# A change to a kernel

A Trainium2 kernel in Tile. Each change is traced through the code before it is run; then its result is given, and at the end why.

## The inputs

From the reference program:

~~~python
kernel_name = 'mk_gps_d2_gnn_r32_340c74'
~~~

The reference program's inputs, by name, type and shape:

~~~text
x: float32 [3125, 256]
src: int32 [50000]
dst: int32 [50000]
edge_attr_2: float32 [50000, 2]
edge_weight: float32 [50000]
L0_gnn_weight: float32 [256, 256]
L0_gnn_bias: float32 [256]
L0_mix_t: float32 [4]
L0_mix_w_qkv: float32 [256, 384]
L0_mix_mem_kv: float32 [2, 4, 32, 4]
L0_mix_w_out: float32 [128, 256]
L0_mix_b_out: float32 [256]
L0_mix_g_out: float32 [256]
L0_mix_g_pre: float32 [256]
L0_ffn_Wr: float32 [256, 8]
L0_ffn_W1s: float32 [256, 1024]
L0_ffn_b1s: float32 [1024]
L0_ffn_W2s: float32 [1024, 256]
L0_ffn_b2s: float32 [256]
L0_ffn_W1p: float32 [8, 256, 1024]
L0_ffn_b1p: float32 [8, 1024]
L0_ffn_W2p: float32 [8, 1024, 256]
L0_ffn_b2p: float32 [8, 256]
L1_gnn_W_forward: float32 [64, 256]
L1_gnn_W_reverse: float32 [64, 256]
L1_gnn_attn_forward: float32 [1, 4, 64]
L1_mix_Wqkv: float32 [1536, 256]
L1_mix_Wout: float32 [256, 512]
L1_mix_bout: float32 [256]
L1_ffn_W_gat: float32 [256, 16]
L1_ffn_att_src: float32 [4, 4]
L1_ffn_att_dst: float32 [4, 4]
L1_ffn_b_gat: float32 [16]
L1_ffn_ln_gamma: float32 [16]
L1_ffn_ln_beta: float32 [16]
L1_ffn_W1: float32 [4, 256, 512]
L1_ffn_b1: float32 [4, 512]
L1_ffn_W2: float32 [4, 512, 256]
L1_ffn_b2: float32 [4, 256]
L1_ffn_edge_index: int32 [2, 32768]
~~~

## The kernel

This version passes the check below. Parts that the changes do not touch are left out, as marked.

~~~python
from contextlib import ExitStack
import concourse.bass as bass
import concourse.tile as tile
from concourse import mybir
from concourse.masks import make_identity
# ... lines 6 to 11 stand in the diff
PSUM = bass.MemoryType.PSUM
DRAM = bass.MemoryType.DRAM
N = 3125
D = 256
P = 125
NT = 25
CHUNKS = ((0, 4), (4, 4), (8, 4), (12, 4), (16, 3), (19, 3), (22, 3))
E = 50000
NJ = 391
LAST = E - 127 * NJ
GROUP = 8
TABLES = 4
# ... lines 24 to 29 stand in the diff
def gather(nc, out, table, idx):
    nc.gpsimd.indirect_dma_start(
        out=out, out_offset=None, in_=table,
        in_offset=bass.IndirectOffsetOnAxis(ap=idx, axis=0))
def scatter(nc, table, idx, rows, add=False):
    kw = {"compute_op": OP.add} if add else {}
    return nc.gpsimd.indirect_dma_start(
        out=table, out_offset=bass.IndirectOffsetOnAxis(ap=idx, axis=0),
        in_=rows, in_offset=None, **kw)
# ... lines 39 to 45 stand in the diff
        self.const = ctx.enter_context(tc.tile_pool(name="const", bufs=1))
        self.dram = ctx.enter_context(tc.tile_pool(name="dram", bufs=1, space=DRAM))
# ... lines 48 to 55 stand in the diff
        nc.gpsimd.memset(self.below, 1.0)
        nc.gpsimd.affine_select(out=self.below, in_=self.below, compare_op=OP.is_gt, fill=0.0,
                                base=0, pattern=[[-1, 128]], channel_multiplier=1)
        self.spare = c.tile([128, 1], F32, name="spare")
        nc.gpsimd.iota(self.spare, pattern=[[0, 1]], base=N, channel_multiplier=1,
                       allow_small_or_imprecise_dtypes=True)
        self.eps = c.tile([128, 1], F32, name="eps")
# ... lines 63 to 66 left out
        total = sum(n for _, n in names)
        self.cols = c.tile([128, total], F32, name="cols")
        self.col_at = {}
        with self.tc.tile_pool(name="c_s", bufs=1) as sp, \
                self.tc.tile_pool(name="c_p", bufs=1, space=PSUM) as pp:
            st = sp.tile([total, 128], F32, name="c_st")
            r = 0
            for name, n in names:
                v = a[name]
                flat = bass.AP(tensor=v.tensor, offset=v.offset, ap=[[128, n], [1, 128]])
                nc.sync.dma_start(st[r:r + n, :], flat)
                self.col_at[name] = r
                r += n
# ... lines 80 to 85 stand in the diff
    def bcast(self, pool, name, parts=P):
        v = self.a[name]
        t = pool.tile([parts, v.size()], F32, name="b_" + name)
        self.nc.sync.dma_start(t, row_bcast(v, parts))
        return t
    def layernorm(self, pool, psum, tag, xT, xn=None):
        nc = self.nc
        st = pool.tile([P, NT, 6], F32, name="ln_st" + tag)
        mv = pool.tile([P, NT, 2], F32, name="ln_mv" + tag)
        rs = pool.tile([P, NT], F32, name="ln_rs" + tag)
        for t0, n in CHUNKS:
            s = slice(t0, t0 + n)
            for t in range(t0, t0 + n):
                nc.vector.bn_stats(st[:, t, :], self.x[:, t, :])
                nc.vector.bn_aggr(mv[:, t, :], st[:, t, :])
            nc.scalar.activation(rs[:, s], mv[:, s, 1], AF.Sqrt, bias=self.eps[:P])
            nc.vector.reciprocal(rs[:, s], rs[:, s])
            if xn is not None:
                row = xn[:, s, :]
            else:
                row = pool.tile([P, 4, D], F32, name="ln_row" + tag, bufs=2)
            for i in range(n):
                t = t0 + i
                nc.vector.tensor_scalar(row[:, i, :], self.x[:, t, :], mv[:, t, 0:1], rs[:, t:t + 1],
                                        op0=OP.subtract, op1=OP.mult)
            for k in range(2):
                pt = psum.tile([128, 4, P], F32, name="ln_pt")
                for i in range(n):
                    nc.tensor.transpose(pt[:, i, :], row[:, i, k * 128:(k + 1) * 128],
                                        self.ident[:P, :P])
                nc.scalar.copy(xT[:, k, t0 * P:(t0 + n) * P],
                               pt[:, :n, :].rearrange("p a b -> p (a b)"))
    def token_matmul(self, out, xT, t, w):
        for k in range(2):
            self.nc.tensor.matmul(out, xT[:, k, t * P:(t + 1) * P], w[:, k, :],
                                  start=(k == 0), stop=(k == 1))
    def edge_column(self, pool, ap, dtype, name, width=1):
        nc = self.nc
        t = pool.tile([128, NJ, width], dtype, name=name)
        nc.vector.memset(t, 0)
        head = bass.AP(tensor=ap.tensor, offset=ap.offset, ap=[[NJ * width, 127], [1, NJ * width]])
        tail = bass.AP(tensor=ap.tensor, offset=ap.offset + 127 * NJ * width,
                       ap=[[LAST * width, 1], [1, LAST * width]])
        nc.sync.dma_start(t[:127].rearrange("p j w -> p (j w)"), head)
        nc.sync.dma_start(t[127:128, :LAST, :].rearrange("p j w -> p (j w)"), tail)
        return t if width > 1 else t.rearrange("p j w -> p (j w)")
    def same_target(self, pool, psum, ps_name, idx_f, j0, n, weight=None, room=GROUP):
# ... lines 133 to 135 left out
        for i0 in range(0, n, 4):
            m = min(4, n - i0)
            pt = psum.tile([128, 4, 128], F32, name=ps_name)
            for i in range(m):
                j = j0 + i0 + i
                nc.tensor.transpose(pt[:, i, :], idx_f[:, j:j + 1].to_broadcast([128, 128]), self.ident)
            for i in range(m):
                j = j0 + i0 + i
                one = idx_f[:, j:j + 1]
                if weight is None:
                    nc.vector.tensor_scalar(S[:, i0 + i, :], pt[:, i, :], one, None, op0=OP.is_equal)
                else:
                    nc.vector.tensor_scalar(S[:, i0 + i, :], pt[:, i, :], one, weight[:, j:j + 1],
                                            op0=OP.is_equal, op1=OP.mult)
                junk = pool.tile([128, 128], F32, name="junk", bufs=2)
                nc.vector.scalar_tensor_tensor(junk, pt[:, i, :], one, self.below,
                                               op0=OP.is_equal, op1=OP.mult,
                                               accum_out=cnt[:, i0 + i:i0 + i + 1])
        nc.vector.tensor_scalar(cnt[:, :n], cnt[:, :n], 1.0, None, op0=OP.min)
        off = pool.tile([128, room], F32, name="off", bufs=2)
        nc.vector.scalar_tensor_tensor(off[:, :n], idx_f[:, j0:j0 + n], self.spare, cnt[:, :n],
                                       op0=OP.subtract, op1=OP.mult)
# ... lines 158 to 234 stand in the diff
            pt = ps_a.tile([128, P], F32, name="ln_pt")
            nc.tensor.transpose(pt, kmx, self.ident[:P, :P])
            kcol = big.tile([128, 2], F32, name="kcol")
            nc.vector.tensor_reduce(kcol[:, 0:1], pt, AX.X, OP.max)
            nc.vector.tensor_reduce(kcol[:, 1:2], mem[:, 0, :], AX.X, OP.max)
            kmax = big.tile([128, 2], F32, name="kmax")
            nc.vector.tensor_tensor(kmax[:, 0:1], kcol[:, 0:1], kcol[:, 1:2], OP.max)
            nc.vector.tensor_scalar(kmax[:, 1:2], kmax[:, 0:1], -1.0, None, op0=OP.mult)
            pt = ps_a.tile([P, 128], F32, name="ln_pt")
            nc.tensor.transpose(pt, kmax[:, 0:1].to_broadcast([128, P]), self.ident)
            kb = big.tile([P, 128], F32, name="kb")
            nc.vector.tensor_copy(kb, pt)
            nc.vector.tensor_sub(k_, k_, kb[:, None, :].to_broadcast([P, NT, 128]))
            nc.scalar.activation(k_, k_, AF.Exp)
            kv_mem = big.tile([128, 2, 4], F32, name="kv_mem")
            nc.scalar.activation(kv_mem[:, 0, :], mem[:, 0, :], AF.Exp, bias=kmax[:, 1:2])
            nc.vector.tensor_copy(kv_mem[:, 1, :], mem[:, 1, :])
            memT = big.tile([4, 2, 128], F32, name="memT")
            for i in range(2):
                pt = ps_a.tile([4, 128], F32, name="ln_pt")
                nc.tensor.transpose(pt, kv_mem[:, i, :], self.ident)
                nc.vector.tensor_copy(memT[:, i, :], pt)
            qh = q.rearrange("p t (h d) -> p t h d", h=4)
            qs = big.tile([P, NT, 4], F32, name="qs")
            nc.vector.tensor_reduce(qs, qh, AX.X, OP.max)
            nc.vector.tensor_sub(qh, qh, qs[:, :, :, None].to_broadcast([P, NT, 4, 32]))
            nc.scalar.activation(q, q, AF.Exp)
            qz = big.tile([P, NT, 4], F32, name="qz")
# ... lines 263 to 268 stand in the diff
                nc.tensor.matmul(pc, v_[:, t, :], k_[:, t, :], start=(t == 0), stop=False)
                nc.tensor.matmul(pd, k_[:, t, :], self.ones[:P], start=(t == 0), stop=False)
            nc.tensor.matmul(pc, memT[:, 1, :], memT[:, 0, :], start=False, stop=True)
            nc.tensor.matmul(pd, memT[:, 0, :], self.ones[:4], start=False, stop=True)
            ctxT = big.tile([128, 128], F32, name="ctxT")
            nc.vector.memset(ctxT, 0.0)
            for h in range(4):
                s = slice(32 * h, 32 * h + 32)
# ... lines 277 to 279 left out
            pm = ps_a.tile([128, D], F32, name="ln_pt")
            nc.tensor.matmul(pm, ctxT, wout, start=True, stop=True)
            cw = big.tile([128, D], F32, name="cw")
            nc.vector.tensor_scalar(cw, pm, den, 32.0 ** -0.5, op0=OP.mult, op1=OP.mult)
            for t0, n in CHUNKS:
                pt = ps_a.tile([128, 4, P], F32, name="ln_pt")
                for i in range(n):
                    nc.tensor.transpose(pt[:, i, :], q[:, t0 + i, :], self.ident[:P, :P])
                qT = ed.tile([128, 4, P], F32, name="qT", bufs=2)
                nc.scalar.copy(qT[:, :n, :], pt[:, :n, :])
                for i in range(n):
                    pm = ps_a.tile([P, D], F32, name="ln_pt")
                    nc.tensor.matmul(pm, qT[:, i, :], cw, start=True, stop=True)
                    nc.vector.tensor_add(ymix[:, t0 + i, :], pm, b_out)
            rn2 = self.inverse_norm(big, ed, ymix, "b")
# ... lines 295 to 309 stand in the diff
        for t in range(NT):
            sq = work.tile([P, D], F32, name="sq", bufs=2)
            nc.scalar.activation(sq, x[:, t, :], AF.Square, accum_out=r[:, t:t + 1])
        nc.scalar.activation(r, r, AF.Sqrt)
        nc.vector.tensor_scalar(r, r, 1e-12, None, op0=OP.max)
        nc.vector.reciprocal(r, r)
        nc.vector.tensor_scalar(r, r, float(D) ** 0.5, None, op0=OP.mult)
        return r
    def top_two(self, pool, v, ne, tag):
# ... lines 319 to 321 left out
        nc.gpsimd.affine_select(out=tie, in_=tie, compare_op=OP.is_gt, fill=0.0, base=0,
                                pattern=[[1, ne], [-1, ne]], channel_multiplier=0)
        mask = pool.tile([P, NT, ne], F32, name="mask" + tag)
        rank = pool.tile([P, NT, ne], F32, name="rank" + tag)
        for t0 in range(0, NT, 5):
            s = slice(t0, t0 + 5)
# ... lines 328 to 330 left out
            other = v[:, s, None, :].to_broadcast(shape)
            own = v[:, s, :, None].to_broadcast(shape)
            nc.vector.tensor_tensor(gt, other, own, OP.is_gt)
            nc.vector.tensor_tensor(eq, other, own, OP.is_equal)
            nc.vector.tensor_mul(eq, eq, tie[:, None, :, :].to_broadcast(shape))
            nc.vector.tensor_add(gt, gt, eq)
            nc.vector.tensor_reduce(rank[:, s, :], gt, AX.X, OP.add)
        nc.vector.tensor_scalar(mask, rank, 2.0, None, op0=OP.is_lt)
        return mask
    def softmax_parts(self, pool, v, ne, tag):
        nc = self.nc
        mx = pool.tile([P, NT], F32, name="sm_mx" + tag)
        nc.vector.tensor_reduce(mx, v, AX.X, OP.max)
        ex = pool.tile([P, NT, ne], F32, name="sm_ex" + tag)
        nc.vector.tensor_sub(ex, v, mx[:, :, None].to_broadcast([P, NT, ne]))
        nc.scalar.activation(ex, ex, AF.Exp)
        return ex
    def normalise(self, pool, v, ne, tag):
        nc = self.nc
        z = pool.tile([P, NT], F32, name="nz" + tag)
        nc.vector.tensor_reduce(z, v, AX.X, OP.add)
        nc.vector.reciprocal(z, z)
        nc.vector.tensor_mul(v, v, z[:, :, None].to_broadcast([P, NT, ne]))
    def unordered(self, group, ins):
        self.tc.declare_no_dep(ins.ins, group=group, reason="rows of their own")
        self.tc.add_to_no_dep_group(group, ins.ins)
    def prepare_slots(self):
        nc = self.nc
# ... lines 359 to 369 stand in the diff
                          self.cols[:, c0:c0 + 64].rearrange("p (e f) -> p e f", e=8))
    def layer0_ffn(self):
        nc, tc, a = self.nc, self.tc, self.a
        NE, FC = 8, 8
        with ExitStack() as c:
            big = c.enter_context(tc.tile_pool(name="f0", bufs=1))
            wp = c.enter_context(tc.tile_pool(name="f0w", bufs=3))
            hp = c.enter_context(tc.tile_pool(name="f0h", bufs=2))
            ps_a = c.enter_context(tc.tile_pool(name="f0pa", bufs=2, space=PSUM))
            ps_h = c.enter_context(tc.tile_pool(name="f0ph", bufs=3, space=PSUM))
            ps_y = c.enter_context(tc.tile_pool(name="f0py", bufs=3, space=PSUM))
# ... lines 381 to 389 left out
            xT = big.tile([128, 2, N], F32, name="xT1")
            rows = big.tile([P, NT, SW], F32, name="rows")
            nc.vector.memset(rows[:, :, 261:SW], 0.0)
            self.layernorm(big, ps_a, "1", xT, rows[:, :, 0:D])
            above = big.tile([128, 128], F32, name="above")
            nc.gpsimd.memset(above, 1.0)
            nc.gpsimd.affine_select(out=above, in_=above, compare_op=OP.is_gt, fill=0.0, base=0,
                                    pattern=[[1, 128]], channel_multiplier=-1)
            full = big.tile([128, 128], F32, name="full")
            nc.vector.memset(full, 1.0)
            lg = big.tile([P, NT, NE], F32, name="lg")
            pl = ps_a.tile([P, NT, NE], F32, name="ln_pt")
            for t in range(NT):
                self.token_matmul(pl[:, t, :], xT, t, wr)
# ... lines 404 to 414 left out
            flat = mask.rearrange("p t e -> p (t e)")
            nc.tensor.matmul(pre.rearrange("p t e -> p (t e)"), above[:P, :P], flat,
                             start=True, stop=True)
            nc.tensor.matmul(tot.rearrange("p t e -> p (t e)"), full[:P, :P], flat,
# ... lines 419 to 422 left out
            zero = big.tile([P, NT], F32, name="zero")
            nc.vector.memset(zero, 0.0)
            for e in range(NE):
                nc.vector.tensor_tensor_scan(run[:, e, :], cnt[:, e, :], zero, 0.0, OP.add, OP.add)
            nbi = big.tile([P, NE], I32, name="nbi")
            nb = big.tile([P, NE], F32, name="nb")
            nc.vector.tensor_scalar(nb, run[:, :, NT - 1], float(BLK - 1), None, op0=OP.add)
# ... lines 430 to 433 left out
            nc.vector.tensor_tensor_scan(end, nb, zero[:, :NE], 0.0, OP.add, OP.add)
            first = big.tile([P, NE], F32, name="first")
            nc.vector.tensor_sub(first, end, nb)
            which = big.tile([1, NBLK, NE], F32, name="which")
            nc.gpsimd.iota(which, pattern=[[1, NBLK], [0, NE]], base=0, channel_multiplier=0,
                           allow_small_or_imprecise_dtypes=True)
            nc.vector.tensor_tensor(which, which, first[:1, None, :].to_broadcast([1, NBLK, NE]), OP.is_ge)
            exf = big.tile([1, NBLK], F32, name="exf")
            nc.vector.tensor_reduce(exf, which[:, :, 1:], AX.X, OP.add)
            exi = big.tile([1, NBLK], I32, name="exi")
            nc.vector.tensor_copy(exi, exf)
            nc.vector.tensor_sub(run, run, cnt)
            nc.vector.scalar_tensor_tensor(run, first[:, :, None].to_broadcast([P, NE, NT]), float(BLK), run,
                                           op0=OP.mult, op1=OP.add)
            val = big.tile([P, NT, NE], F32, name="val")
            nc.vector.scalar_tensor_tensor(val, pre, 1.0, run.rearrange("p e t -> p t e"),
                                           op0=OP.add, op1=OP.add)
            nc.vector.tensor_mul(val, val, mask)
            ab = big.tile([P, 2, NT], F32, name="ab")
            nc.vector.tensor_reduce(ab[:, 0, :], val, AX.X, OP.max)
            nc.vector.tensor_reduce(ab[:, 1, :], val, AX.X, OP.add)
            nc.vector.tensor_sub(ab[:, 1, :], ab[:, 1, :], ab[:, 0, :])
            for i in range(2):
                sel = big.tile([P, NT, NE], F32, name="sel", bufs=2)
                nc.vector.tensor_tensor(sel, val, ab[:, i, :, None].to_broadcast([P, NT, NE]), OP.is_equal)
                nc.vector.tensor_mul(sel, sel, g8)
# ... lines 460 to 466 stand in the diff
            for t in range(NT):
                for i in range(2):
                    self.unordered("slots", scatter(nc, self.slots[:], abi[:, i, t:t + 1], rows[:, t, :]))
            gT = big.tile([NE + 1, N], F32, name="gT")
            for t0, n in CHUNKS:
                pt = ps_a.tile([NE + 1, 4, P], F32, name="ln_pt")
# ... lines 473 to 476 left out
            def hidden(t0, n):
                h = hp.tile([128, FC, 4 * P], F32, name="h")
                for f in range(FC):
                    ph = ps_h.tile([128, 4 * P], F32, name="ph")
                    for k in range(2):
                        nc.tensor.matmul(ph[:, :n * P], w1s[:, k, f * 128:(f + 1) * 128],
                                         xT[:, k, t0 * P:(t0 + n) * P], start=(k == 0), stop=(k == 1))
                    nc.scalar.activation(h[:, f, :n * P], ph[:, :n * P], AF.Gelu,
                                         bias=self.col("L0_ffn_b1s", f))
# ... lines 486 to 489 left out
                    py = ps_y.tile([P, D], F32, name="py")
# ... lines 491 to 496 left out
            for t0, n in CHUNKS:
# ... lines 498 to 501 left out
            base = big.tile([128, BLK // 128], F32, name="slot_no")
            nc.gpsimd.iota(base, pattern=[[128, BLK // 128]], base=0, channel_multiplier=1,
                           allow_small_or_imprecise_dtypes=True)
            SB = BLK // 128
            def block_in(b):
                e = nc.sync.value_load(exi[0:1, b:b + 1], min_val=0, max_val=NE - 1)
# ... lines 508 to 510 left out
                rw_ = wp.tile([128, SB, SW], F32, name="srow")
                nc.sync.dma_start(rw_, self.slots[b * BLK:(b + 1) * BLK, :].rearrange("(i p) w -> p i w", p=128))
                nc.sync.dma_start(w1, a["L0_ffn_W1p"][bass.ds(e, 1)].rearrange("o (k p) f -> p (o k) f", p=128))
                nc.sync.dma_start(w2, a["L0_ffn_W2p"][bass.ds(e, 1)].rearrange("o (c p) m -> p (o c) m", p=128))
                nc.sync.dma_start(b1, self.b1p[bass.ds(e, 1)].rearrange("o p f -> p (o f)"))
                return w1, w2, b1, rw_
            def block_hidden(b, w1, w2, b1, r):
                xs = hp.tile([128, 2, BLK], F32, name="xs")
                pt = ps_a.tile([128, 2, SB, 128], F32, name="ln_pt")
# ... lines 520 to 522 left out
                nc.vector.tensor_copy(xs, pt.rearrange("p k i b -> p k (i b)"))
                h = hp.tile([128, FC, BLK], F32, name="h")
                for f in range(FC):
                    ph = ps_h.tile([128, BLK], F32, name="ph")
                    for k in range(2):
                        nc.tensor.matmul(ph, w1[:, k, f * 128:(f + 1) * 128], xs[:, k, :],
                                         start=(k == 0), stop=(k == 1))
                    nc.scalar.activation(h[:, f, :], ph, AF.Gelu, bias=b1[:, f:f + 1])
                own = hp.tile([128, SB, 4], F32, name="own")
                at, mine = own[:, :, 3], own[:, :, 0:2]
                nc.vector.tensor_scalar(at, base, float(b * BLK), None, op0=OP.add)
                nc.vector.tensor_tensor(mine, r[:, :, D + 2:D + 4],
                                        at[:, :, None].to_broadcast([128, SB, 2]), OP.is_equal)
                gt = hp.tile([128, SB, 2], F32, name="gt")
                nc.vector.tensor_mul(gt, mine, r[:, :, D:D + 2])
                nc.vector.tensor_reduce(own[:, :, 2], gt, AX.X, OP.add)
                to = hp.tile([128, SB, 2], F32, name="to")
                nc.vector.scalar_tensor_tensor(to[:, :, 0], r[:, :, D + 4], -2.0 * N, at,
                                               op0=OP.add, op1=OP.subtract)
                nc.vector.tensor_scalar(to[:, :, 1], to[:, :, 0], float(N), None, op0=OP.add)
                nc.vector.tensor_mul(to, to, mine)
                nc.vector.tensor_reduce(own[:, :, 0], to, AX.X, OP.add)
                toi = hp.tile([128, SB], I32, name="toi")
                nc.vector.scalar_tensor_tensor(toi, at, 2.0 * N, own[:, :, 0], op0=OP.add, op1=OP.add)
                to = toi
                return w2, h, own, to
            def block_out(w2, h, own, to):
                for i in range(SB):
                    py = ps_y.tile([128, D], F32, name="py")
# ... lines 552 to 555 left out
                    nc.vector.tensor_scalar(yo, py, own[:, i, 2:3], None, op0=OP.mult)
                    self.unordered("y2", scatter(nc, self.y2[:], to[:, i:i + 1], yo))
            todo = None
            for b in range(NBLK):
                ins = block_in(b)
                nxt = block_hidden(b, *ins)
# ... lines 562 to 567 left out
            for t0, n in CHUNKS:
                s = slice(t0, t0 + n)
                for i in range(2):
                    r = wp.tile([P, 4, D], F32, name=f"w{i + 1}")
                    nc.sync.dma_start(r[:, :n, :], rows_of(self.y2[i * N:(i + 1) * N])[:, s, :])
                    nc.vector.tensor_add(self.x[:, s, :], self.x[:, s, :], r[:, :n, :])
    def layer1_mix(self):
        nc, tc, a = self.nc, self.tc, self.a
        W, HD = 68, 64
        half = 25 * GROUP
        with ExitStack() as c:
            ed = c.enter_context(tc.tile_pool(name="l1e", bufs=1))
            src = self.edge_column(ed, a["src"], I32, "e_src")
            dst = self.edge_column(ed, a["dst"], I32, "e_dst")
            att = self.edge_column(ed, a["edge_attr_2"], F32, "e_att", 2)
            dst_f = ed.tile([128, NJ], F32, name="e_dstf")
            nc.vector.tensor_copy(dst_f, dst)
            ex = ed.tile([128, NJ, 4], F32, name="e_ex")
            msgs = [ed.tile([128, half, W], F32, name="msgs0"), None]
            tab1 = self.dram.tile([N, 2 * W], F32, name="tab1")
            tabs = [self.dram.tile([N + 128, 260], F32, name=f"acc1_{k}") for k in range(TABLES)]
            gp = c.enter_context(tc.tile_pool(name="l1g", bufs=2))
            def collect(j0, j1):
                m0 = 0 if j0 < half else half
                mt = msgs[0] if j0 < half else msgs[1]
                for j in range(j0, j1, GROUP):
                    n = min(GROUP, j1 - j)
                    g = gp.tile([128, GROUP, 2 * W], F32, name="g1")
                    for i in range(n):
                        gather(nc, g[:, i, :], tab1[:], src[:, j + i:j + i + 1])
                    o = mt[:, j - m0:j - m0 + n, :]
                    d = att[:, j:j + n, :]
                    nc.vector.tensor_mul(o, g[:, :n, :W], d[:, :, 0:1].to_broadcast([128, n, W]))
                    nc.vector.tensor_mul(g[:, :n, W:], g[:, :n, W:],
                                         d[:, :, 1:2].to_broadcast([128, n, W]))
                    nc.vector.tensor_add(o, o, g[:, :n, W:])
            with ExitStack() as m:
                big = m.enter_context(tc.tile_pool(name="l1", bufs=1))
                wk = m.enter_context(tc.tile_pool(name="l1w", bufs=2))
                ps_a = m.enter_context(tc.tile_pool(name="l1pa", bufs=2, space=PSUM))
                ps_k = m.enter_context(tc.tile_pool(name="l1pk", bufs=4, space=PSUM))
                ps_c = m.enter_context(tc.tile_pool(name="l1pc", bufs=1, space=PSUM))
# ... lines 610 to 613 left out
                pt = ps_a.tile([HD, 4], F32, name="ln_pt")
# ... lines 615 to 621 left out
                        pt = ps_a.tile([128, HD], F32, name="ln_pt")
                        nc.tensor.transpose(pt, wk_, self.ident[:HD, :HD])
                        nc.vector.tensor_copy(wcat[:, k, i * W:i * W + HD], pt)
                        pt = ps_a.tile([128, 4], F32, name="ln_pt")
                        nc.tensor.matmul(pt, wk_, attnT, start=True, stop=True)
                        nc.vector.tensor_copy(wcat[:, k, i * W + HD:(i + 1) * W], pt)
                xT = big.tile([128, 2, N], F32, name="xT2")
                with tc.tile_pool(name="l1l", bufs=1) as lp:
                    self.layernorm(lp, ps_a, "2", xT)
                for t0, n in CHUNKS:
                    st = wk.tile([P, 4, 2 * W], F32, name="t1_st")
                    for i in range(n):
                        pm = ps_a.tile([P, 2 * W], F32, name="ln_pt")
# ... lines 635 to 637 left out
                zero = wk.tile([128, 260], F32, name="zero", bufs=1)
# ... lines 639 to 647 left out
            ps_t = c.enter_context(tc.tile_pool(name="l1pt", bufs=2, space=PSUM))
            ps_m = c.enter_context(tc.tile_pool(name="l1pm", bufs=3, space=PSUM))
# ... lines 650 to 653 left out
            real = ed.tile([128, NJ], F32, name="e_real")
            nc.gpsimd.memset(real, 0.0)
            nc.gpsimd.affine_select(out=real, in_=real, compare_op=OP.is_gt, fill=-BIG, base=E,
                                    pattern=[[-1, NJ]], channel_multiplier=-NJ)
# ... lines 658 to 669 left out
            for j0 in range(0, NJ, GROUP):
                n = min(GROUP, NJ - j0)
                S, target = self.same_target(gb, ps_t, "ptgt", dst_f, j0, n)
                for i in range(n):
# ... lines 674 to 680 left out
                    pm = ps_m.tile([128, 260], F32, name="pmsg")
# ... lines 682 to 701 left out
    def galerkin(self, big, wk, ps_a, ps_k, ps_c, xT):
# ... lines 703 to 709 left out
                pt = ps_a.tile([128, 4, 128], F32, name="ln_pt")
# ... lines 711 to 748 left out
            pt = ps_a.tile([128, 4, 128], F32, name="ln_pt")
# ... lines 750 to 753 left out
        for hp in range(4):
            pm = ps_a.tile([128, D], F32, name="ln_pt")
# ... lines 756 to 760 left out
        for k in range(2):
            pm = ps_a.tile([128, D], F32, name="ln_pt")
# ... lines 763 to 768 left out
        for t in range(NT):
            pm = ps_k.tile([P, D], F32, name="pk")
            self.token_matmul(pm, xT, t, g)
            nc.vector.tensor_add(self.x[:, t, :], self.x[:, t, :], pm)
    def layer1_ffn(self):
        nc, tc, a = self.nc, self.tc, self.a
        NE, FC = 4, 4
        NJ2 = 256
        KT, SETS = 4, 3
        R = 32
        with ExitStack() as c:
            big = c.enter_context(tc.tile_pool(name="f1", bufs=1))
            ps_a = c.enter_context(tc.tile_pool(name="f1pa", bufs=2, space=PSUM))
# ... lines 782 to 794 left out
            xT = big.tile([128, 2, N], F32, name="xT3")
            with tc.tile_pool(name="f1l", bufs=1) as lp:
                self.layernorm(lp, ps_a, "3", xT)
                srow = lp.tile([P, NT, 20], F32, name="srow")
                ph = ps_a.tile([P, NT, 16], F32, name="ln_pt")
# ... lines 800 to 803 left out
                prod = lp.tile([P, NT, 16], F32, name="prod")
# ... lines 805 to 815 left out
                tabs = [self.dram.tile([N + 128, R], F32, name=f"accg{k}") for k in range(KT * SETS)]
# ... lines 817 to 826 left out
            wk = work.enter_context(tc.tile_pool(name="f1w", bufs=2))
            ga = work.enter_context(tc.tile_pool(name="f1g", bufs=2))
            steps = NJ2 // KT
# ... lines 830 to 866 left out
                pv = ps_a.tile([128, KT, 20], F32, name="ln_pt")
# ... lines 868 to 959 left out
            with tc.tile_pool(name="f1s", bufs=1) as sp:
# ... lines 961 to 1006 left out
~~~

## The check

Each version is built for the chip and then run in the instruction-level simulator with its race detector on. The run must end, and the outputs must be finite and agree with the reference within bounds. A version can fail by a data race, a semaphore race, a deadlock, NaN or inf, wrong values, a read of memory that it has not written, or a refusal by the build. The simulator fills memory that was never written with NaN and refuses most reads of bytes that still belong to an earlier tile. Tile gives a tile its slot at its first write; tiles of one tag take their slots in the order in which the code first writes them, while other ready work may be reordered; a deadlock over slots is found when the kernel is built.

## Change 1, to the kernel above

~~~diff
--- before.py
+++ after.py
@@ -6,6 +6,7 @@
 from concourse._compat import with_exitstack
 F32 = mybir.dt.float32
 I32 = mybir.dt.int32
+BF16 = mybir.dt.bfloat16
 AF = mybir.ActivationFunctionType
 OP = mybir.AluOpType
 AX = mybir.AxisListType
@@ -24,6 +25,10 @@
 BLK = 256
 NBLK = 2 * N // BLK + 8
 SLOTS = NBLK * BLK
+HALO = 40
+WIDTHS = (16,) + (32,) * 10 + (24, 16, 8, 7)
+DRIFT = 560
+RUNS = ((0, 4), (4, 4), (8, 5), (13, 4), (17, 4), (21, 2), (23, 1), (24, 1))
 SW = 264
 LN_EPS = 1e-5
 BIG = 1e30
@@ -39,7 +44,12 @@
 def row_bcast(ap, parts):
     return bass.AP(tensor=ap.tensor, offset=ap.offset, ap=[[0, parts], [1, ap.size()]])
 def rows_of(table):
-    return table.rearrange("(p t) d -> p t d", p=P)
+    return table.rearrange("(t p) d -> p t d", p=P)
+def overlapping(ap, start, steps):
+    return bass.AP(tensor=ap.tensor, offset=ap.offset + start,
+                   ap=[list(ap.ap[0])] + [list(s) for s in steps])
+def flat_row(ap, start, steps):
+    return bass.AP(tensor=ap.tensor, offset=ap.offset + start, ap=[list(s) for s in steps])
 class Kernel:
     def __init__(self, ctx, tc, a, out):
         self.tc, self.nc, self.a, self.out = tc, tc.nc, a, out
@@ -48,8 +58,6 @@
     def constants(self):
         nc, a, c = self.nc, self.a, self.const
         self.x = c.tile([P, NT, D], F32, name="x")
-        for t0, n in CHUNKS:
-            nc.sync.dma_start(self.x[:, t0:t0 + n, :], rows_of(a["x"])[:, t0:t0 + n, :])
         self.ident = c.tile([128, 128], F32, name="ident")
         make_identity(nc, self.ident)
         self.below = c.tile([128, 128], F32, name="below")
@@ -80,6 +88,9 @@
             pt = pp.tile([128, total], F32, name="c_pt")
             nc.tensor.transpose(pt, st, self.ident[:total, :total])
             nc.vector.tensor_copy(self.cols, pt)
+    def load_x(self):
+        for t0, n in CHUNKS:
+            self.nc.sync.dma_start(self.x[:, t0:t0 + n, :], rows_of(self.a["x"])[:, t0:t0 + n, :])
     def col(self, name, i):
         j = self.col_at[name] + i
         return self.cols[:, j:j + 1]
@@ -158,77 +169,243 @@
         target = pool.tile([128, room], I32, name="target", bufs=3)
         nc.vector.tensor_sub(target[:, :n], idx_f[:, j0:j0 + n], off[:, :n])
         return S, target
+    def edge_codes(self, ed):
+        nc, a = self.nc, self.a
+        src = self.edge_column(ed, a["src"], I32, "e_src")
+        H = HALO + 1
+        dst = ed.tile([128, H + NJ], I32, name="e_dsth")
+        nc.vector.memset(dst, 0)
+        nc.vector.memset(dst[0:1, 0:H], -1)
+        v = a["dst"]
+        nc.sync.dma_start(dst[0:1, H:], flat_row(v, 0, [[1, 1], [1, NJ]]))
+        nc.sync.dma_start(dst[1:127, :], flat_row(v, NJ - H, [[NJ, 126], [1, H + NJ]]))
+        nc.sync.dma_start(dst[127:128, :H + LAST], flat_row(v, 127 * NJ - H, [[1, 1], [1, H + LAST]]))
+        wgt = self.edge_column(ed, a["edge_weight"], F32, "e_w")
+        self.codes = self.dram.tile([HALO + 128 * NJ + HALO, 1], F32, name="codes")
+        self.weights0 = self.dram.tile([128 * NJ + HALO, 1], F32, name="weights0")
+        margin = ed.tile([1, 2, 128], F32, name="e_margin")
+        pads = 128 * NJ - E + HALO
+        nc.gpsimd.iota(margin[:, 0, :], pattern=[[1, 128]], base=N * N + E, channel_multiplier=0,
+                       allow_small_or_imprecise_dtypes=True)
+        nc.vector.memset(margin[:, 1, :], -1.0)
+        nc.sync.dma_start(flat_row(self.codes[:], HALO + E, [[1, 1], [1, pads]]), margin[:, 0, :pads])
+        nc.sync.dma_start(flat_row(self.codes[:], 0, [[1, 1], [1, HALO]]), margin[:, 1, :HALO])
+        dst_f = ed.tile([128, H + NJ], F32, name="e_dstf")
+        nc.vector.tensor_copy(dst_f, dst)
+        code = ed.tile([128, NJ], F32, name="e_code")
+        nc.vector.scalar_tensor_tensor(code, dst_f[:, H:], float(N), src, op0=OP.mult, op1=OP.add)
+        for table, col, first in ((self.codes, code, HALO), (self.weights0, wgt, 0)):
+            nc.sync.dma_start(flat_row(table[:], first, [[NJ, 127], [1, NJ]]), col[:127])
+            nc.sync.dma_start(flat_row(table[:], first + 127 * NJ, [[LAST, 1], [1, LAST]]),
+                              col[127:128, :LAST])
+        zero = ed.tile([1, 128], F32, name="e_zero")
+        nc.vector.memset(zero, 0.0)
+        nc.sync.dma_start(flat_row(self.weights0[:], E, [[1, 1], [1, pads]]), zero[:, :pads])
+        return dst_f
+    def edge_order(self, ed, psum, dst_f):
+        nc = self.nc
+        H = HALO + 1
+        d = dst_f[:, H:]
+        f = ed.tile([128, NJ], F32, name="e_flag")
+        g = ed.tile([128, NJ], F32, name="e_flag2")
+        nc.gpsimd.iota(g, pattern=[[1, NJ]], base=0, channel_multiplier=NJ,
+                       allow_small_or_imprecise_dtypes=True)
+        real = ed.tile([128, NJ], F32, name="e_real")
+        nc.gpsimd.memset(real, 1.0)
+        nc.gpsimd.affine_select(out=real, in_=real, compare_op=OP.is_gt, fill=0.0, base=E,
+                                pattern=[[-1, NJ]], channel_multiplier=-NJ)
+        nc.vector.scalar_tensor_tensor(f, d, 16.0, g, op0=OP.mult, op1=OP.subtract)
+        nc.vector.tensor_mul(f, f, f)
+        nc.vector.tensor_scalar(f, f, float(DRIFT * DRIFT), None, op0=OP.is_gt)
+        nc.vector.tensor_tensor(g, dst_f[:, H - 1:H - 1 + NJ], d, OP.is_gt)
+        nc.vector.tensor_add(f, f, g)
+        nc.vector.tensor_tensor(g, dst_f[:, 0:NJ], d, OP.is_ge)
+        nc.vector.tensor_add(f, f, g)
+        nc.vector.tensor_mul(f, f, real)
+        n = ed.tile([128, 1], F32, name="e_bad")
+        nc.vector.tensor_reduce(n, f, AX.X, OP.add)
+        full = ed.tile([128, 128], F32, name="e_full")
+        nc.vector.memset(full, 1.0)
+        pt = psum.tile([128, 1], F32, name="ln_pt")
+        nc.tensor.matmul(pt, full, n, start=True, stop=True)
+        self.off = self.const.tile([128, 1], F32, name="off")
+        nc.vector.tensor_scalar(self.off, pt, 1.0, None, op0=OP.min)
+        self.bad = self.const.tile([1, 1], I32, name="bad")
+        nc.vector.tensor_copy(self.bad, pt[0:1, :])
+    def edge_chunk(self, pool, k, c):
+        nc = self.nc
+        e0 = 128 * sum(WIDTHS[:c])
+        F, K = WIDTHS[c], HALO
+        C = pool.tile([128, F + 2 * K], F32, name="ch_code", bufs=3)
+        nc.sync.dma_start(C, flat_row(self.codes[:], e0, [[F, 128], [1, F + 2 * K]]))
+        W = pool.tile([128, F + K], F32, name="ch_w", bufs=3)
+        nc.sync.dma_start(W, flat_row(self.weights0[:], e0, [[F, 128], [1, F + K]]))
+        same = pool.tile([128, F + K, K], BF16, name="ch_same", bufs=1)
+        nc.vector.tensor_tensor(same, C[:, :F + K, None].to_broadcast([128, F + K, K]),
+                                overlapping(C, 1, [[1, F + K], [1, K]]), OP.is_equal)
+        prod = pool.tile([128, F, K], F32, name="ch_prod", bufs=1)
+        nc.vector.tensor_mul(prod, same[:, K:, :], overlapping(W, 1, [[1, F], [1, K]]))
+        more = pool.tile([128, F], F32, name="ch_more")
+        nc.vector.tensor_reduce(more, prod, AX.X, OP.add)
+        wsum = pool.tile([128, F], F32, name="ch_sum", bufs=3)
+        nc.vector.tensor_add(wsum, more, W[:, :F])
+        dup = pool.tile([128, F], F32, name="ch_dup")
+        flat = same.rearrange("p i k -> p (i k)")
+        nc.vector.tensor_reduce(dup, overlapping(flat, K - 1, [[K, F], [K - 1, K]]), AX.X, OP.max)
+        own = C[:, K:K + F]
+        off = pool.tile([128, F], F32, name="ch_off")
+        nc.vector.scalar_tensor_tensor(off, k[F], float(N * N + e0), own,
+                                       op0=OP.add, op1=OP.subtract)
+        nc.vector.scalar_tensor_tensor(off, dup, self.off, off, op0=OP.max, op1=OP.mult)
+        place = pool.tile([128, F], I32, name="ch_place", bufs=3)
+        nc.vector.tensor_add(place, off, own)
+        for f in range(F):
+            self.unordered("adj", scatter(nc, self.adj[:], place[:, f:f + 1], wsum[:, f:f + 1]))
     def layer0_mix(self):
         nc, tc, a = self.nc, self.tc, self.a
         with ExitStack() as c:
-            big = c.enter_context(tc.tile_pool(name="l0", bufs=1))
-            ed = c.enter_context(tc.tile_pool(name="l0e", bufs=1))
-            ps_t = c.enter_context(tc.tile_pool(name="l0pt", bufs=2, space=PSUM))
-            ps_m = c.enter_context(tc.tile_pool(name="l0pm", bufs=2, space=PSUM))
+            keep = c.enter_context(tc.tile_pool(name="l0", bufs=1))
+            ch = c.enter_context(tc.tile_pool(name="l0c", bufs=2))
             ps_a = c.enter_context(tc.tile_pool(name="l0pa", bufs=2, space=PSUM))
             ps_c = c.enter_context(tc.tile_pool(name="l0pc", bufs=1, space=PSUM))
-            wg = big.tile([128, 2, D], F32, name="wg")
-            nc.sync.dma_start(wg, a["L0_gnn_weight"].rearrange("(k p) m -> p k m", p=128))
+            ps_m = c.enter_context(tc.tile_pool(name="l0pm", bufs=4, space=PSUM))
+            with tc.tile_pool(name="l0d", bufs=1) as dp:
+                dst_f = self.edge_codes(dp)
+                self.adj = self.dram.tile([N * N + 128 * NJ, 1], F32, name="adj")
+                zero = keep.tile([P, N], F32, name="zero")
+                nc.vector.memset(zero, 0.0)
+                filled = 0
+                def fill(upto):
+                    nonlocal filled
+                    while filled < min(upto, NT):
+                        rows = self.adj[filled * P * N:(filled + 1) * P * N]
+                        self.unordered("adj", nc.sync.dma_start(rows.rearrange("(p s) o -> p (s o)", p=P), zero))
+                        filled += 1
+                fill(3)
+                self.load_x()
+                wg = keep.tile([128, 2, D], F32, name="wg")
+                nc.sync.dma_start(wg, a["L0_gnn_weight"].rearrange("(k p) m -> p k m", p=128))
+                number = {}
+                for F in sorted(set(WIDTHS)):
+                    number[F] = keep.tile([128, F], F32, name=f"number{F}")
+                    nc.gpsimd.iota(number[F], pattern=[[1, F]], base=0, channel_multiplier=F,
+                                   allow_small_or_imprecise_dtypes=True)
+                ends = [128 * sum(WIDTHS[:i]) for i in range(len(WIDTHS) + 1)]
+                chunk = 0
+                def edges(upto):
+                    nonlocal chunk
+                    while chunk < min(upto, len(WIDTHS)):
+                        fill((ends[chunk + 1] + DRIFT) // 2000 + 1)
+                        self.edge_chunk(ch, number, chunk)
+                        chunk += 1
+                        if chunk + 2 < len(ends):
+                            fill((ends[chunk + 2] + DRIFT) // 2000 + 1)
+                self.edge_order(dp, ps_a, dst_f)
+                edges(2)
+            sup = keep.tile([P, NT, D], F32, name="sup")
+            with tc.tile_pool(name="l0x", bufs=1) as big:
+                wqkv = big.tile([128, 2, 384], F32, name="wqkv")
+                nc.sync.dma_start(wqkv, a["L0_mix_w_qkv"].rearrange("(k p) m -> p k m", p=128))
+                wout = big.tile([128, D], F32, name="wout")
+                nc.sync.dma_start(wout, a["L0_mix_w_out"])
+                mem = big.tile([128, 2, 4], F32, name="mem")
+                for i in range(2):
+                    nc.sync.dma_start(mem[:, i, :], a["L0_mix_mem_kv"][i].rearrange("h d m -> (h d) m"))
+                b_gnn = self.bcast(big, "L0_gnn_bias")
+                b_out = self.bcast(big, "L0_mix_b_out")
+                g_out = self.bcast(big, "L0_mix_g_out")
+                xn = big.tile([P, NT, D], F32, name="xn")
+                xT = big.tile([128, 2, N], F32, name="xT0")
+                self.layernorm(big, ps_a, "0", xT, xn)
+                for t in range(NT):
+                    pm = ps_a.tile([P, D], F32, name="ln_pt")
+                    self.token_matmul(pm, xT, t, wg)
+                    nc.scalar.copy(sup[:, t, :], pm)
+                edges(3)
+                self.prepare_slots()
+                self.linear_attention(big, ps_a, ps_c, xT, xn, wqkv, wout, mem, b_out, g_out, edges)
+                nc.vector.tensor_add(self.x, self.x, xn)
+                nc.vector.tensor_add(self.x, self.x, b_gnn[:, None, :].to_broadcast([P, NT, D]))
+            ap = c.enter_context(tc.tile_pool(name="l0a", bufs=7))
+            loaded, mats = 0, {}
+            def load(upto):
+                nonlocal loaded
+                while loaded < upto:
+                    m = ap.tile([P, N], F32, name="adjT")
+                    rows = self.adj[loaded * P * N:(loaded + 1) * P * N]
+                    ins = nc.sync.dma_start(m, rows.rearrange("(p s) o -> p (s o)", p=P))
+                    tc.add_to_no_dep_group("adj", ins.ins)
+                    mats[loaded] = m
+                    loaded += 1
+            for b0, n in RUNS:
+                need = next(i for i, e in enumerate(ends) if e >= min(2000 * (b0 + n) + DRIFT, E))
+                edges(need)
+                load(b0 + n)
+                for a0 in range(0, NT, 2):
+                    m = min(2, NT - a0)
+                    pm = ps_m.tile([P, 2, D], F32, name="psum")
+                    for i in range(m):
+                        for b in range(b0, b0 + n):
+                            nc.tensor.matmul(pm[:, i, :], mats[b][:, (a0 + i) * P:(a0 + i + 1) * P], sup[:, b, :],
+                                             start=(b == b0), stop=(b == b0 + n - 1))
+                    xs = self.x[:, a0:a0 + m, :]
+                    nc.vector.tensor_add(xs, xs, pm[:, :m, :])
+            self.sup_table = self.dram.tile([N, D], F32, name="support")
+            nc.sync.dma_start(rows_of(self.sup_table[:]), sup)
+        self.layer0_any_order()
+    def layer0_any_order(self):
+        nc, tc, a = self.nc, self.tc, self.a
+        bad = nc.values_load(self.bad[0:1, 0:1], min_val=0, max_val=4 * E)
+        with tc.If(bad > 0), ExitStack() as c:
+            ed = c.enter_context(tc.tile_pool(name="g0", bufs=1))
+            ps_t = c.enter_context(tc.tile_pool(name="g0pt", bufs=2, space=PSUM))
+            ps_m = c.enter_context(tc.tile_pool(name="g0pm", bufs=2, space=PSUM))
             src = self.edge_column(ed, a["src"], I32, "e_src")
             dst = self.edge_column(ed, a["dst"], I32, "e_dst")
             wgt = self.edge_column(ed, a["edge_weight"], F32, "e_w")
-            wqkv = big.tile([128, 2, 384], F32, name="wqkv")
-            nc.sync.dma_start(wqkv, a["L0_mix_w_qkv"].rearrange("(k p) m -> p k m", p=128))
-            wout = big.tile([128, D], F32, name="wout")
-            nc.sync.dma_start(wout, a["L0_mix_w_out"])
-            mem = big.tile([128, 2, 4], F32, name="mem")
-            for i in range(2):
-                nc.sync.dma_start(mem[:, i, :], a["L0_mix_mem_kv"][i].rearrange("h d m -> (h d) m"))
-            b_gnn = self.bcast(big, "L0_gnn_bias")
-            b_out = self.bcast(big, "L0_mix_b_out")
-            g_out = self.bcast(big, "L0_mix_g_out")
-            ymix = big.tile([P, NT, D], F32, name="ymix")
-            nc.vector.memset(ymix, 0.0)
-            zrow = big.tile([128, D], F32, name="zrow")
-            nc.vector.memset(zrow, 0.0)
+            src_f = ed.tile([128, NJ], F32, name="e_srcf")
+            nc.vector.tensor_copy(src_f, src)
+            zero = ed.tile([128, NT * D], F32, name="g0_zero")
+            nc.vector.memset(zero, 0.0)
             tabs = []
             for k in range(TABLES):
                 tab = self.dram.tile([N + 128, D], F32, name=f"acc0_{k}")
-                nc.sync.dma_start(rows_of(tab[:N]), ymix)
-                nc.sync.dma_start(tab[N:], zrow)
+                nc.sync.dma_start(rows_of(tab[:N]), zero[:P].rearrange("p (t d) -> p t d", t=NT))
+                nc.sync.dma_start(tab[N:], zero[:, :D])
                 tabs.append(tab)
-            xn = big.tile([P, NT, D], F32, name="xn")
-            xT = big.tile([128, 2, N], F32, name="xT0")
-            self.layernorm(big, ps_a, "0", xT, xn)
-            sup = self.dram.tile([N, D], F32, name="support")
-            for t0, n in CHUNKS:
-                st = ed.tile([P, 4, D], F32, name="sup_st", bufs=2)
-                for i in range(n):
-                    pm = ps_a.tile([P, D], F32, name="ln_pt")
-                    self.token_matmul(pm, xT, t0 + i, wg)
-                    nc.scalar.copy(st[:, i, :], pm)
-                nc.sync.dma_start(rows_of(sup)[:, t0:t0 + n, :], st[:, :n, :])
-            self.prepare_slots()
-            src_f = ed.tile([128, NJ], F32, name="e_srcf")
-            nc.vector.tensor_copy(src_f, src)
-            def edges(j0):
+            for j0 in range(0, NJ, GROUP):
                 n = min(GROUP, NJ - j0)
                 S, target = self.same_target(ed, ps_t, "ptgt", src_f, j0, n, wgt)
                 for i in range(n):
                     j = j0 + i
                     g = ed.tile([128, D], F32, name="msg", bufs=6)
-                    gather(nc, g, sup[:], dst[:, j:j + 1])
+                    gather(nc, g, self.sup_table[:], dst[:, j:j + 1])
                     pm = ps_m.tile([128, D], F32, name="pmsg")
                     nc.tensor.matmul(pm, S[:, i, :], g, start=True, stop=True)
                     v = ed.tile([128, D], F32, name="summed", bufs=6)
                     nc.scalar.copy(v, pm)
                     scatter(nc, tabs[j % TABLES][:], target[:, i:i + 1], v, add=True)
-            for j0 in range(0, NJ, GROUP):
-                edges(j0)
+            for t0, n in CHUNKS:
+                s = slice(t0, t0 + n)
+                for tab in tabs:
+                    r = ed.tile([P, 4, D], F32, name="sup_st", bufs=2)
+                    nc.sync.dma_start(r[:, :n, :], rows_of(tab[:N])[:, s, :])
+                    nc.vector.tensor_add(self.x[:, s, :], self.x[:, s, :], r[:, :n, :])
+    def linear_attention(self, big, ps_a, ps_c, xT, xn, wqkv, wout, mem, b_out, g_out, edges):
+        nc = self.nc
+        with self.tc.tile_pool(name="l0w", bufs=2) as ed:
             for k in range(2):
                 nc.vector.tensor_scalar(wqkv[:, k, :], wqkv[:, k, :], self.col("L0_mix_g_pre", k), None,
                                         op0=OP.mult)
             rn = self.inverse_norm(big, ed, xn, "a")
+            nc.vector.tensor_add(self.x, self.x, xn)
+            ymix = xn
             qkv = big.tile([P, NT, 384], F32, name="qkv")
             for t in range(NT):
                 pm = ps_a.tile([P, 384], F32, name="ln_pt")
                 self.token_matmul(pm, xT, t, wqkv)
                 nc.scalar.activation(qkv[:, t, :], pm, AF.Copy, scale=rn[:, t:t + 1])
+            edges(4)
             q, k_, v_ = qkv[:, :, 0:128], qkv[:, :, 128:256], qkv[:, :, 256:384]
             kmx = big.tile([P, 128], F32, name="kmx")
             nc.vector.tensor_reduce(kmx, k_.rearrange("p t d -> p d t"), AX.X, OP.max)
@@ -263,6 +440,7 @@
             nc.vector.tensor_reduce(qz, qh, AX.X, OP.add)
             nc.vector.reciprocal(qz, qz)
             nc.vector.tensor_mul(qh, qh, qz[:, :, :, None].to_broadcast([P, NT, 4, 32]))
+            edges(5)
             pc = ps_c.tile([128, 128], F32, name="pctx")
             pd = ps_c.tile([128, 1], F32, name="pden")
             for t in range(NT):
@@ -295,15 +473,6 @@
             for t in range(NT):
                 nc.vector.scalar_tensor_tensor(ymix[:, t, :], ymix[:, t, :], rn2[:, t:t + 1], g_out,
                                                op0=OP.mult, op1=OP.mult)
-            nc.vector.tensor_add(self.x, self.x, xn)
-            nc.vector.tensor_add(self.x, self.x, ymix)
-            nc.vector.tensor_add(self.x, self.x, b_gnn[:, None, :].to_broadcast([P, NT, D]))
-            for t0, n in CHUNKS:
-                s = slice(t0, t0 + n)
-                for tab in tabs:
-                    r = ed.tile([P, 4, D], F32, name="sup_st", bufs=2)
-                    nc.sync.dma_start(r[:, :n, :], rows_of(tab[:N])[:, s, :])
-                    nc.vector.tensor_add(self.x[:, s, :], self.x[:, s, :], r[:, :n, :])
     def inverse_norm(self, pool, work, x, tag):
         nc = self.nc
         r = pool.tile([P, NT], F32, name="rn" + tag)
@@ -359,11 +528,12 @@
         self.slots = self.dram.tile([SLOTS, SW], F32, name="slots")
         self.y2 = self.dram.tile([2 * N + SLOTS, D], F32, name="y2")
         with self.tc.tile_pool(name="ps", bufs=1) as sp:
-            e = sp.tile([128, SW], F32, name="empty")
+            e = sp.tile([128, 8, SW], F32, name="empty")
             nc.vector.memset(e, 0.0)
-            nc.vector.memset(e[:, 258:260], -1.0)
-            nc.sync.dma_start(self.slots[:].rearrange("(b p) w -> p b w", p=128),
-                              e[:, None, :].to_broadcast([128, SLOTS // 128, SW]))
+            nc.vector.memset(e[:, :, 258:260], -1.0)
+            m = SLOTS // 1024
+            nc.sync.dma_start(self.slots[:].rearrange("(p b r) w -> p b (r w)", p=128, r=8),
+                              e.rearrange("p r w -> p (r w)")[:, None, :].to_broadcast([128, m, 8 * SW]))
         self.b1p = self.dram.tile([8, 128, 8], F32, name="b1p")
         c0 = self.col_at["L0_ffn_b1p"]
         nc.sync.dma_start(self.b1p[:].rearrange("e p f -> p e f"),
@@ -460,7 +630,7 @@
                 nc.vector.tensor_reduce(rows[:, :, D + i], sel, AX.X, OP.add)
             nc.vector.tensor_scalar(ab, ab, 1.0, None, op0=OP.subtract)
             nc.vector.tensor_copy(rows[:, :, D + 2:D + 4].rearrange("p t i -> p i t"), ab)
-            nc.gpsimd.iota(rows[:, :, D + 4:D + 5], pattern=[[1, NT], [0, 1]], base=0, channel_multiplier=NT,
+            nc.gpsimd.iota(rows[:, :, D + 4:D + 5], pattern=[[P, NT], [0, 1]], base=0, channel_multiplier=1,
                            allow_small_or_imprecise_dtypes=True)
             abi = big.tile([P, 2, NT], I32, name="abi")
             nc.vector.tensor_copy(abi, ab)
~~~

### Trace

1. Hunks in order.
   - New constants: HALO 40, WIDTHS, DRIFT, RUNS, BF16.
   - `rows_of` becomes token = t*125+p. Helpers `overlapping` and `flat_row` are added.
   - The x load moves into `load_x`.
   - `edge_codes` fills DRAM `codes` and `weights0`. `edge_order` sets `self.off` and `self.bad`. `edge_chunk` merges duplicates and scatters into `adj`.
   - `layer0_mix` zero-fills `adj`, scatters, loads [125, 3125] tiles (tag `adjT`, 7 slots) and multiplies into `ps_m`.
   - `layer0_any_order` keeps the old path under `If`. `linear_attention` reuses `xn` as `ymix`.
   - The `slots` fill is reshaped, and the token iota becomes `[[P, NT], [0, 1]]` with multiplier 1.

2. Do the chunks cover all edges? 16 + 320 + 24 + 16 + 8 + 7 = 391 = NJ. For the last chunk e0 = 49152 and F = 7. The code read ends at 49152 + 127*7 + 87 = 50128, exactly 128*391 + 80. The weight read ends at 50088, the size of `weights0`.

3. Are the halos written? `margin[:, 1, :HALO]` covers codes 0 to 39. The two column stores cover 40 to 50039 (LAST = 343). `pads` = 48 + 40 = 88 covers 50040 to 50127. Weights E to 50087 come from `zero[:, :pads]`. Every byte is written under ordinary tracking before the chunk loads, so no unwritten read arises here.

4. Is duplicate merging indexed correctly? `same[i,k]` compares C[i] with C[i+1+k]; the largest index is F+2K-1, inside the tile. The forward sum reads W[f+1+k], at most F+K-1. For an earlier equal edge, i = f+K-1-k, with flat index fK + (K-1)K - k(K-1). The access `K - 1, [[K, F], [K - 1, K]]` gives the same set. Codes reach about 9.82 million, below 2^24, where the Trainium skill calls VectorE's fp32 arithmetic exact. Duplicates go to N*N+e, at most N*N+50047, inside `adj`. Pads hold N*N+e themselves, so no two scatters share an address.

5. Does unsorted input break it? `edge_order` sets `off` to 1, every edge goes to the spare region, the dense product is zero, and the `If` branch adds the old result from `sup_table`. Sorted input keeps equal destinations within 40 positions by the `dst_f[:, 0:NJ]` test. Row 0's first 41 entries are -1, so the first edges are not flagged. Values close.

6. Memory. PSUM: `ps_a` 2, `ps_c` 2 tags, `ps_m` 4, together 8 banks; [125, 2, 256] fp32 is 2048 bytes, one bank. The group for i=0 is finished before i=1 starts, so the later bit clear is harmless. SBUF in attention: const about 28 KB, keep 41 KB, chunks 15 KB, `l0x` 102 KB, `l0w` 6 KB, about 192 KB of roughly 208. RUNS needs at most 5 of the 7 `adjT` slots at once.

7. Layout. `rows` carries t*125+p from the new iota, and y2 is read back with the new `rows_of`: consistent. Slots: NBLK = 32, SLOTS = 8192, m = 8, and 128*8*8 = 8192 rows. `ymix = xn` follows `nc.vector.tensor_add(self.x, self.x, xn)`, and attention works from `xT`, so the overwrite is ordered by tracked tiles. The left-out uses of `rows_of` cannot be checked here.

8. Are the right adj rows filled and loaded? For RUNS (0, 4), 8560 edges are needed; ends are 0, 2048, 6144, 10240, so need = 3 and fills reach (10240+560)//2000+1 = 6. A middle run up to 17 needs 34560 and takes the chunk ending at 34816. The last takes all chunks, and fill is clamped at 25. The index cover is complete.

9. What orders a zero fill before the scatter into the same rows? The fill is `self.unordered("adj", nc.sync.dma_start(...))`: it is declared without dependence on group "adj" and then added as a member. The scatter is `self.unordered("adj", scatter(...))`: it is declared without dependence on that same group, whose members now include the fills. So Tile's edge from scatter to fill is dropped. In the old use on "slots" the initial fill is a plain DMA outside the group, so that edge stayed there.

10. Is there another path? Scatter waits on `place` and `wsum`, which come from C and W, loaded on nc.sync after the fill. C depends on `codes`, not on `adj`. Chunk 0: `fill(3)` is issued, later C and W, then 16 scatters on the GpSimd queue. After chunk 0, fill((6144+560)//2000+1 = 4) issues tile 3. Chunk 1, edges 2048 to 6143, nominally reaches destination 6143/16 = 383, in tile 3 (375 to 499). So chunk 1 writes words of tile 3, whose 1.56 MB fill precedes only small C and W loads on the queue. In a middle trip, chunk 5 ends at 22528, nominal destination 1408 in tile 11, and its fills are again only issued earlier.

11. Could the order on the sync queue serve as the edge? The Trainium skill on DMA says completion is not FIFO per issuing engine and that ordering comes from the full completion semaphore. A 125-partition fill runs on 5 engines by its divisor rule, while a 128-partition C load runs on 16, so C's completion does not establish the fill's. Issuing one chunk ahead gives time, not order. A fill landing after a scatter would erase weights.

12. Do the loads have the same gap? `load` only calls `add_to_no_dep_group`, without `declare_no_dep`, so a load still waits for earlier fills and scatters. Later scatters skip it, but DRIFT keeps their real addresses in other tiles. This side closes.

13. Weighing. Indices, coverage, space and the fallback close. The riskiest access is the scatter into freshly zeroed `adj` rows, and no printed line orders it behind the fill. The overlap of addresses is certain for sorted input, and in the unsorted case scatters go to the spare area that no fill touches. What remains open is whether the detector honours the declared group or the queue order. The forecast is a data race on DRAM `adj` between zero fill and scatter.

Verdict before the run: it fails with a data race (chance of passing: 42 in 100).

### Result

The version passed the check. It also gave the right result on a Trainium2 chip.

## Why change 1 passed

A near version was refused by the build:

~~~text
ValueError: Not enough space for pool "l0w" with 5.9375 kb per partition, max_allocated=0 in MemoryType.SB. There was 2.875 kb per partition left
  Pool allocated at kernel.py:395
  line 1171, in kernel: kernel_body(tc, args, out)
~~~

From that version to this one (the hunks that bear on the fault; 7 others are left out):

~~~diff
--- before.py
+++ after.py
@@ -312,5 +315,4 @@
                 b_out = self.bcast(big, "L0_mix_b_out")
                 g_out = self.bcast(big, "L0_mix_g_out")
-                ymix = big.tile([P, NT, D], F32, name="ymix")
                 xn = big.tile([P, NT, D], F32, name="xn")
                 xT = big.tile([128, 2, N], F32, name="xT0")
@@ -322,7 +324,6 @@
                 edges(3)
                 self.prepare_slots()
-                self.linear_attention(big, ps_a, ps_c, xT, xn, wqkv, wout, mem, ymix, b_out, g_out, edges)
+                self.linear_attention(big, ps_a, ps_c, xT, xn, wqkv, wout, mem, b_out, g_out, edges)
                 nc.vector.tensor_add(self.x, self.x, xn)
-                nc.vector.tensor_add(self.x, self.x, ymix)
                 nc.vector.tensor_add(self.x, self.x, b_gnn[:, None, :].to_broadcast([P, NT, D]))
             ap = c.enter_context(tc.tile_pool(name="l0a", bufs=7))
@@ -391,5 +392,5 @@
                     nc.sync.dma_start(r[:, :n, :], rows_of(tab[:N])[:, s, :])
                     nc.vector.tensor_add(self.x[:, s, :], self.x[:, s, :], r[:, :n, :])
-    def linear_attention(self, big, ps_a, ps_c, xT, xn, wqkv, wout, mem, ymix, b_out, g_out, edges):
+    def linear_attention(self, big, ps_a, ps_c, xT, xn, wqkv, wout, mem, b_out, g_out, edges):
         nc = self.nc
         with self.tc.tile_pool(name="l0w", bufs=2) as ed:
@@ -398,4 +399,6 @@
                                         op0=OP.mult)
             rn = self.inverse_norm(big, ed, xn, "a")
+            nc.vector.tensor_add(self.x, self.x, xn)
+            ymix = xn
             qkv = big.tile([P, NT, 384], F32, name="qkv")
             for t in range(NT):
~~~

The run settles the space question. The near version had both `ymix` and `xn` as [125, 25, 256] fp32 tiles in `l0x`. Pool `l0w` asks for `sq` 2 x 1024 B and `qT` 2 x 2016 B after 32-byte padding: 6080 B, the message's 5.9375 KiB. Only 2.875 KiB was left, 3.0625 short.

Dropping `ymix = big.tile([P, NT, D], F32, name="ymix")` frees 25600 B, 25 KiB, so `l0w` fits. The larger `empty` and the new `real` sit in `ps` and `l0d`, closed before `l0w` opens.

The reuse is sound through order. `inverse_norm(big, ed, xn, "a")` and `nc.vector.tensor_add(self.x, self.x, xn)` read `xn` before `ymix = xn`; attention reads `xT`; the later `tensor_add(self.x, self.x, xn)` adds the mix. Tile tracks these accesses. The deciding rule, pool space per partition, comes from the message.

The declared group leaves the fill and the scatter on `adj` without a Tile edge; what remains is that the fills stand ahead of the C and W loads on the sync queue. The detector accepted it and the chip run was right, but what kept it clean in the detector no run shows. The declaration may exempt the pair.

The trace in hindsight. Step 13 went wrong. From steps 9 to 11 it turned a missing Tile edge in `self.unordered("adj", nc.sync.dma_start(...))` into a reported race. Step 13 itself called open whether the detector honours the declared group or the queue order, yet forecast a data race. The printed code does not show how the detector treats the group. Step 11 is also false in its conclusion that C's completion does not establish the fill's. By the DMA skill page, a DMA from this queue on k engines uses the lowest-numbered k, and each engine's semaphore increment lands only after every earlier write from that engine. The C load's 16 engines include the fill's 5, so C's full count covers a fill issued before it, provided that the scheduler kept the code's order, which is not printed. The passing version keeps these lines, and only its own run speaks for them.

Step 8 gives six fills for run (0, 4). After chunk 2, `chunk` is 3 and `ends[chunk + 2]` is 18432, so the loop also fills ahead to (18432+560)//2000+1 = 10; and `edges(5)` has already run in attention, leaving (26624+560)//2000+1 = 14 tiles before the first run. The coverage conclusion stands. Step 10 misreads the same index: after chunk 0 the call uses `ends[3]` = 10240 and fills to 6, not 4, so tiles 3, 4 and 5 are all issued before chunk 1's loads.

Steps 6 and 7 did reach the space total and the `ymix = xn` order, and both held.

To carry over. When a change drops a tile by reusing another's storage, check that the old contents' last read precedes the first overwrite and recount the pool bytes. When instructions are put in a declared no-dependence group, the missing edge alone does not establish that the checker will report a race.
